# A change to a kernel

A Trainium2 kernel in raw Bass. Each change is traced through the code before it is run; then its result is given, and at the end why.

## The inputs

From the reference program:

~~~python
kernel_name = 'mk_adj_resnorm_d1_adj_r2_b3974e'
_drawn_inputs = setup_inputs
def setup_inputs(seed: int=0):
    np.random.seed(seed)
    _w = jnp.asarray
    def _rec_inputs():
        import jax
        import jax.numpy as jnp
        _gk = jax.random.key(seed)
        x = -0.0002928 + 1 * jax.random.normal(jax.random.fold_in(_gk, 1), (2048, 512), jnp.float32)
        _w = (1.0 + jnp.arange(2048, dtype=jnp.float32)) ** (-0.5)
        _w = _w / _w.mean()
        _pij = jnp.clip(0.00195312 * _w[:, None] * _w[None, :], 0.0, 1.0)
        _a = jax.random.uniform(jax.random.fold_in(_gk, 2), (2048, 2048)) < _pij
        _af = _a.astype(jnp.float32)
        adj = _af
        return (x, adj)
    x, adj = _rec_inputs()
    def _L0_gnn_setup():
        import jax, jax.numpy as jnp
        import numpy as np
        N = 2048
        D_IN = 512
        H = 16
        DH = D_IN // H
        ALPHA = 0.2
        MASK_VAL = -65500.0
        key = jax.random.key(seed)
        ks = jax.random.split(key, 7)
        x = jax.random.normal(ks[0], (N, D_IN), dtype=jnp.float32)
        adj = jax.random.randint(ks[1], (N, N), 0, 2).astype(jnp.float32)
        s = 1.0 / np.sqrt(D_IN)
        W_seq = jax.random.normal(ks[2], (D_IN, D_IN), dtype=jnp.float32) * s
        a1 = jax.random.normal(ks[3], (DH,), dtype=jnp.float32) / np.sqrt(DH)
        a2 = jax.random.normal(ks[4], (DH,), dtype=jnp.float32) / np.sqrt(DH)
        W_out = jax.random.normal(ks[5], (D_IN, D_IN), dtype=jnp.float32) * s
        b_out = jax.random.normal(ks[6], (D_IN,), dtype=jnp.float32) * 0.01
        return {'x': x, 'adj': adj, 'W_seq': W_seq, 'a1': a1, 'a2': a2, 'W_out': W_out, 'b_out': b_out}
    _L0_gnn_all = _L0_gnn_setup()
    _L0_gnn_in = {k: v for k, v in _L0_gnn_all.items() if k in ('W_seq', 'a1', 'a2', 'W_out', 'b_out')}
    del _L0_gnn_all
    return {'x': x, 'adj': adj, 'L0_gnn_W_seq': _L0_gnn_in['W_seq'], 'L0_gnn_a1': _L0_gnn_in['a1'], 'L0_gnn_a2': _L0_gnn_in['a2'], 'L0_gnn_W_out': _L0_gnn_in['W_out'], 'L0_gnn_b_out': _L0_gnn_in['b_out']}
def setup_inputs(seed=0):
    import zlib
    import numpy as np
    out = dict(_drawn_inputs(seed))
    spreads = {}
    factors = {'L0_gnn_b_out': 7.183}
    for name, (base, spread) in spreads.items():
        noise = np.random.default_rng([zlib.crc32(name.encode()), seed]).standard_normal(out[name].shape)
        drawn = base * np.exp(spread * noise) if base else spread * noise
        out[name] = jnp.asarray(drawn.astype(out[name].dtype))
    for name, factor in factors.items():
        out[name] = (out[name] * factor).astype(out[name].dtype)
    return out
~~~

## The kernel

This version passes the check below. Parts that the changes do not touch are left out, as marked.

~~~python
from contextlib import ExitStack
import concourse.bass as bass
from concourse import mybir
F32 = mybir.dt.float32
F16 = mybir.dt.float16
U32 = mybir.dt.uint32
I8 = mybir.dt.int8
F8 = mybir.dt.float8e4
ALU = mybir.AluOpType
ACT = mybir.ActivationFunctionType
AX = mybir.AxisListType
P = 128
N, D, H, DH = 2048, 512, 16, 32
NT = N // P
KT = D // P
SLOPE = 0.2
EPS = 1e-5
HW = DH + 1
VW = 2 * HW
LO = (2.0 ** 11, 1.0)
TOP = 2.0 ** 13
TINY = 2.0 ** -100
EDGE = 56.0
BASE = 64.0
RING = NT
GRP = 4
GROUPS = H // GRP
ITB = 3
BANKS = -(-NT // ITB)
FULL = NT // ITB * ITB
XS, STAGE = 6, 4
FIVE, SIX, SEVEN = (1, 4, 7, 10, 13), (1, 4, 6, 9, 11, 14), (1, 3, 6, 8, 10, 12, 14)
DVE_TILES = (SIX, SIX, SEVEN, SEVEN, SIX, SIX, SIX, FIVE, SIX, SIX, SIX, FIVE, SIX, SEVEN, SEVEN, SEVEN)
MID, MID_AT = (0,) + (2,) * (H - 1), 7
ROUNDS = (4, 4, 4, 4, 4, 4, 4, 4, 4, 4, 4, 4, 5, 5, 6, 0)
SPLITS = ((1, 2, 3), (4,), (5,), (6,), (7,), (8,), (9,), (10,), (11,), (12,), (13,), (14,), (15,), (), (), ())
SUMS_AT = (None, 1) + (4,) * (H - 2)
VALUES_AT = ((0, 5, 10),) + ((1,),) * (H - 1)
HIGH_AT = ((3, 8, 13),) + ((6,),) * (H - 1)
LOW_AT = ((5, 10, 14),) + ((9,),) * (H - 1)
ADJ_SUMS_AT = (None, 2) + (6,) * (H - 2)
FINISH_AT = (11, 12, 13)
LAST = 6
def round_range(h):
    first = sum(ROUNDS[:h])
    return range(first, first + ROUNDS[h])
def dve_count(h, jt):
    return sum(len(DVE_TILES[k]) for k in range(h)) + sum(j in DVE_TILES[h] for j in range(jt + 1))
def act_count(h, jt):
    return NT * h + jt + 1 - dve_count(h, jt)
def gat_kernel(nc, x, adj, W_seq, a1, a2, W_out, b_out, out):
    with ExitStack() as ctx:
        def sb(name, shape, dt):
            return ctx.enter_context(nc.sbuf_tensor(name, shape, dt))
        def sem(name):
            return ctx.enter_context(nc.semaphore(name))
        adj8 = sb("adj8", [P, NT, N], I8)
        Vp = sb("Vp", [P, H, NT, 2, VW], F16)
        acc = sb("acc", [P, NT, H * HW], F32)
# ... lines 60 to 66 left out
        vsc = sb("vsc", [P, H], F32)
        seq = acc[:].rearrange("p t (h c) -> p t h c", c=HW)
# ... lines 69 to 73 left out
        WC = half + H
        flat = Vp[:].rearrange("p h t s c -> p (h t s c)")
        HV = NT * 2 * VW
# ... lines 77 to 84 left out
        E = tring[:, NT - 1, :].bitcast(F32).rearrange("p (t s h) -> p t s h", t=NT, s=2)
# ... lines 86 to 92 left out
        Wo_sb = abc[:, 0, :].rearrange("p (k n) -> p k n", k=KT)
        free = flat.bitcast(F32)
        def pair(k):
            return free[:, 2 * k * D:2 * (k + 1) * D].rearrange("p (r n) -> p r n", r=2)
        xr, hT, zt, et, yt, ot = (pair(k) for k in range(6))
        HID = 4
        hid = free[:, 18 * D:(18 + HID) * D].rearrange("p (r n) -> p r n", r=HID)
        bout = free[:, 14 * D:15 * D]
        rden = free[:, 15 * D:15 * D + NT * H].rearrange("p (t h) -> p t h", t=NT)
        stats = free[:, 16 * D:16 * D + 12].rearrange("p (r c) -> p r c", r=2)
        mv = free[:, 16 * D + 12:16 * D + 16].rearrange("p (r c) -> p r c", r=2)
        rstd = free[:, 16 * D + 16:16 * D + 18]
        shift = free[:, 16 * D + 20:16 * D + 22]
        idl = free[:, 17 * D:17 * D + P]
        mhalf = free[:, 16 * D + 18:16 * D + 19]
        sums = ctx.enter_context(nc.psum_tensor("sums", [P, BANKS, 512], F32))
        bank = [sums[:, k, :] for k in range(BANKS)]
        bank += [ctx.enter_context(nc.psum_tensor(f"bank{k}", [P, 512], F32))[:] for k in range(BANKS, 8)]
        turned_a = (bank[0], bank[0], bank[1], bank[4])
        spread_a = (bank[2], bank[0], bank[1], bank[4])
        scratch = nc.dram_tensor("a_rows", [H, N], F32, kind="Internal")
# ... lines 114 to 132 left out
        bank0_done, low_copied, joined = sem("bank0_done"), sem("low_copied"), sem("joined")
        adj_done, adj_copied, fin_step = sem("adj_done"), sem("adj_copied"), sem("fin_step")
        wo_loaded, bout_loaded = sem("wo_loaded"), sem("bout_loaded")
        xr_loaded = [sem("xr_loaded0"), sem("xr_loaded1")]
        stored = [sem("stored0"), sem("stored1")]
        den_inv, rden_ready, mhalf_set = sem("den_inv"), sem("rden_ready"), sem("mhalf_set")
        hid_ready, h_turned, h_copied, z_made = (sem(s) for s in ("hid_ready", "h_turned", "h_copied", "z_made"))
        shift_ready, out_last = sem("shift_ready"), sem("out_last")
        z_ready, zneg_ready, e_ready, elu_ready, y_ready = (sem(s) for s in ("z_ready", "zneg_ready", "e_ready", "elu_ready", "y_ready"))
        stats_ready, mv_ready, v_eps, rstd_ready, out_ready = (sem(s) for s in ("stats_ready", "mv_ready", "v_eps", "rstd_ready", "out_ready"))
        block = ctx.enter_context(nc.Block())
        x_n = x.rearrange("(q p s) d -> q s p d", p=P, s=2)
        out_n = out.rearrange("(q p s) d -> q s p d", p=P, s=2)
        adj_n = adj.rearrange("(q p s) n -> q s p n", p=P, s=2)
        def x_t(t):
            return x_n[t // 2, t % 2]
        def slot(jt):
            return tring[:, jt, :]
        def slot_free(eng, h, jt):
            if h > 0:
                eng.wait_ge(t_free, NT * (h - 1) + jt + 1)
            else:
                eng.wait_ge(adj_turned, NT)
        def row(h):
            return abc[:, h % 2, :]
        def row_loaded(eng, h):
            if h == 0:
                eng.wait_ge(row0_copied, 4)
            else:
                eng.wait_ge(abc_loaded[h % 2], 16 * ((h + 1) // 2))
        @block.sync
        def _(sp):
            def load_x(t):
                if t >= XS:
                    sp.wait_ge(x_turned, t - XS + 1)
                sp.dma_start(xs[:, t % XS, :], x_t(t)).then_inc(x_loaded[t % XS], 16)
            def load_adj(t):
                if t >= STAGE:
                    sp.wait_ge(adj_cast, t - STAGE + 1)
                sp.dma_start(stage[:, t % STAGE, :], adj_n[t // 2, t % 2]).then_inc(adj_loaded[t % STAGE], 16)
            load_x(0)
            for r, a in enumerate((a1, a2)):
                sp.dma_start(a12_row[:, r * DH:(r + 1) * DH], a.rearrange("(o d) -> o d", o=1)).then_inc(a12_loaded, 16)
            for k in range(KT):
                sp.dma_start(Wx[:, k, :, 0:half], W_seq[k * P:(k + 1) * P, :].rearrange("p (s c) -> p s c", s=2)).then_inc(w_loaded[k], 16)
            for t in range(1, XS - 2):
                load_x(t)
            for t in range(NT):
                load_adj(t)
                if t + XS - 2 < NT:
                    load_x(t + XS - 2)
            for c in range(4):
                sp.wait_ge(a_copied, c + 1)
                sp.dma_start(scratch[:, c * 512:(c + 1) * 512], aT[:, c * 512:(c + 1) * 512]).then_inc(a_stored[c], 16)
            for c in range(4):
                sp.wait_ge(a_stored[c], 16)
            sp.wait_ge(row0_spread, 4)
            for h in range(1, H):
                if h == 1:
                    sp.wait_ge(seq_made, NT)
                if h >= 2:
                    sp.wait_ge(t_ready, NT * (h - 1))
                sp.dma_start(row(h), scratch[h:h + 1, :].partition_broadcast(P)).then_inc(abc_loaded[h % 2], 16)
            sp.wait_ge(t_ready, NT * (H - 1))
            sp.dma_start(Wo_sb, W_out.rearrange("(k p) n -> p k n", p=P)).then_inc(wo_loaded, 16)
            sp.wait_ge(t_free, NT * (H - 2))
            sp.dma_start(bout, b_out.rearrange("(o d) -> o d", o=1).partition_broadcast(P)).then_inc(bout_loaded, 16)
            for i in range(NT + 2):
                r = i % 2
                if i < NT:
                    if i >= 2:
                        sp.wait_ge(y_ready, i - 1)
                    sp.dma_start(xr[:, r, :], x_t(i)).then_inc(xr_loaded[r], 16)
                if i >= 2:
                    if i <= NT:
                        sp.wait_ge(out_ready, i - 1)
                    else:
                        sp.wait_ge(out_last, 1)
                    sp.dma_start(out_n[(i - 2) // 2, i % 2], ot[:, r, :]).then_inc(stored[r], 16)
            for q in range(2):
                sp.wait_ge(stored[q], 16 * NT // 2)
        @block.tensor
        def _(pe):
            pe.wait_ge(ident, 2)
            def turn_x(t):
                r = t % 2
                pe.wait_ge(x_loaded[t % XS], 16 * (t // XS + 1))
                if t >= 2:
                    pe.wait_ge(x_copied, t - 1)
                for k in range(KT):
                    mm = pe.transpose(bank[r][:, k * P:(k + 1) * P], xs[:, t % XS, k * P:(k + 1) * P], idf)
                mm.then_inc(x_turned, 1)
            def project(t):
                r = t % 2
                pe.wait_ge(x_copied, t + 1)
                if t >= 2:
                    pe.wait_ge(seq_copied, t - 1)
                for k in range(KT):
                    if t == 0:
                        pe.wait_ge(wa_ready, 2 * k + 2)
                    for s in range(2):
                        mm = pe.matmul(bank[2 + 2 * s + r][:, 0:WC], xT[:, r, k * P:(k + 1) * P], Wx[:, k, s, :],
                                       start=(k == 0), stop=(k == KT - 1))
                mm.then_inc(seq_made, 1)
            def turn_adj(it):
                r = it % 2
                pe.wait_ge(adj_fixed, it + 1)
                if it >= 2:
                    pe.wait_ge(adj_ready[r], it // 2)
                for q in range(NT // 2):
                    mm = pe.transpose(bank[6 + r].bitcast(F16)[:, q * P:(q + 1) * P],
                                      tring[:, it, 2 * q * P:2 * (q + 1) * P].bitcast(F16), idh)
                mm.then_inc(adj_turned, 1)
            def turn_a(tiles):
                for t in tiles:
                    mm = pe.transpose(turned_a[t // 4][0:H, t % 4 * P:(t % 4 + 1) * P], ab[:, t, 0:H], idf)
                    if t % 4 == 3:
                        mm.then_inc(a_turned, 1)
            pe.wait_ge(ones_set, 1)
            pe.wait_ge(a12_loaded, 32)
            pe.matmul(bank[5][:, 0:2 * DH], ones[0:1, :], a12_row, start=True, stop=True).then_inc(a12_spread, 1)
            turn_x(0)
            for t in range(NT - 2):
# ... lines 256 to 269 left out
            def spread_row0(c):
                pe.wait_ge(a_copied, c + 1)
                pe.matmul(spread_a[c], ones[0:1, :], aT[0:1, c * 512:(c + 1) * 512], start=True, stop=True).then_inc(row0_spread, 1)
# ... lines 273 to 290 left out
            def mask_products(h, jt, tiles):
                for it in tiles:
                    b, c = it // ITB, it % ITB
                    mm = pe.matmul(bank[b][:, c * 2 * VW:(c + 1) * 2 * VW],
                                   slot(jt)[:, it * P:(it + 1) * P].bitcast(F8), Vp[:, h, jt, :, :],
                                   start=(jt == 0 and c == 0), stop=(jt == NT - 1), skip_group_check=True)
                return mm
            def adj_products(s):
                it, g = s % NT, s // NT
                pe.wait_ge(v_ready, GRP * (g + 1) + 1)
                if s >= 2:
                    pe.wait_ge(adj_copied, s - 1)
                for jt in range(NT):
                    for part in range(2):
                        mm = pe.matmul(bank[6 + s % 2][:, 0:GRP * HW], adj8[:, jt, it * P:(it + 1) * P].bitcast(F8),
                                       Vp[:, GRP * g:GRP * (g + 1), jt, part, HW:VW],
                                       start=(jt == 0 and part == 0), stop=(jt == NT - 1 and part == 1))
                mm.then_inc(adj_done, 1)
            for h in range(H):
                pe.wait_ge(v_ready, h + 2 if h > 0 else 1)
                if h > 0:
                    pe.wait_ge(joined, h)
                for jt in range(NT if h < H - 1 else NT - LAST):
                    if h == 0 and jt == NT // 2:
# ... lines 315 to 320 left out
                if h == H - 1:
                    for b in range(BANKS):
# ... lines 323 to 326 left out
                        if b == 0:
                            mm.then_inc(bank0_done, 1)
                    mm.then_inc(t_free, LAST)
                for s in round_range(h)[MID[h]:]:
                    adj_products(s)
# ... lines 332 to 334 left out
            for i in range(NT + 1):
                if i < NT:
# ... lines 337 to 339 left out
                    for k in range(KT):
                        mm = pe.transpose(bank[6 + i % 2][:, k * P:(k + 1) * P], hid[:, i % HID, k * P:(k + 1) * P], idl)
                    mm.then_inc(h_turned, 1)
                if i >= 1:
                    q = (i - 1) % 2
                    pe.wait_ge(h_copied, i)
                    if i <= 2:
                        pe.wait_ge(joined, H + i - 1)
                    else:
                        pe.wait_ge(z_ready, i - 2)
                    for k in range(KT):
                        mm = pe.matmul(bank[q], hT[:, q, k * P:(k + 1) * P], Wo_sb[:, k, :],
                                       start=(k == 0), stop=(k == KT - 1))
                    mm.then_inc(z_made, 1)
        @block.scalar
        def _(act):
            def copy_x(t):
                r = t % 2
                act.wait_ge(x_turned, t + 1)
                if t >= 2:
                    act.wait_ge(seq_made, t - 1)
                act.copy(xT[:, r, :], bank[r]).then_inc(x_copied, 1)
            def cast_adj(it):
                r = it % 2
                act.wait_ge(adj_loaded[it % STAGE], 16 * (it // STAGE + 1))
                if it >= 2:
                    act.wait_ge(noedge_set, it - 1)
                act.activation(tring[:, it, :], stage[:, it % STAGE, :], ACT.Copy, bias=BASE, scale=EDGE,
                               accum_out=deg[:, r:r + 1]).then_inc(adj_cast, 1)
            def copy_adj(it):
                act.wait_ge(adj_turned, it + 1)
                turned = bank[7].bitcast(I8).rearrange("p (q i s) -> p q s i", q=NT // 2, s=2)
                act.activation(adj8[:].rearrange("p (q s) n -> p q s n", s=2)[:, :, :, it * P:(it + 1) * P],
                               turned, ACT.Copy, bias=-BASE).then_inc(adj_ready[1], 1)
            def copy_a(c):
                act.wait_ge(a_turned, c + 1)
                act.copy(aT[:, c * 512:(c + 1) * 512], turned_a[c][0:H, :]).then_inc(a_copied, 1)
            def copy_row0(c):
                act.wait_ge(row0_spread, c + 1)
                act.copy(row(0)[:, c * 512:(c + 1) * 512], spread_a[c]).then_inc(row0_copied, 1)
# ... lines 380 to 396 left out
            for n, heads in enumerate((slice(0, 1), slice(1, H))):
                act.wait_ge(e_in, n + 1)
                act.activation(E[:, :, 1, heads], E[:, :, 0, heads], ACT.Exp, scale=-SLOPE).then_inc(e_out, 1)
                act.wait_ge(e_out, 2 * n + 1)
                act.activation(E[:, :, 0, heads], E[:, :, 0, heads], ACT.Exp, scale=-1.0).then_inc(e_out, 1)
            def split_high(k, tiles=slice(0, NT)):
                act.wait_ge(xp_made, k + 2 if k > 0 else tiles.stop // (NT // 2))
                for s in range(2):
                    high = act.activation(Vp[:, k, tiles, 0, s * HW:(s + 1) * HW], xp[:, tiles, s, :], ACT.Copy, scale=1.0 / LO[s])
                high.then_inc(high_made, 1)
            def copy_adj_sums(s):
                it, g = s % NT, s // NT
                act.wait_ge(adj_done, s + 1)
                act.activation(acc[:, it, GRP * HW * g:GRP * HW * (g + 1)], bank[6 + s % 2][:, 0:GRP * HW],
                               ACT.Copy).then_inc(adj_copied, 1)
            def by_bank(tiles):
                return sums[:, tiles.start // ITB:tiles.stop // ITB, 0:ITB * 2 * VW].rearrange("p b (c w) -> p b c w", c=ITB)
            def copy_low(tiles):
                for s in range(2):
                    if tiles.stop <= FULL:
                        into = low[:, tiles, s * HW:(s + 1) * HW].rearrange("p (b c) w -> p b c w", c=ITB)
                        made = by_bank(tiles)[:, :, :, VW + s * HW:VW + (s + 1) * HW]
                    else:
                        into, made = low[:, FULL, s * HW:(s + 1) * HW], bank[BANKS - 1][:, VW + s * HW:VW + (s + 1) * HW]
                    copied = act.activation(into, made, ACT.Copy, scale=1.0 / LO[s])
                return copied
            for h in range(H):
                row_loaded(act, h)
                among, behind = ([], []) if h == 0 else (list(round_range(h - 1)[:MID[h - 1]]), list(round_range(h - 1)[MID[h - 1]:]))
                for jt in range(NT):
                    if jt not in DVE_TILES[h]:
# ... lines 428 to 430 left out
                        act.activation(slot(jt), row(h), ACT.Sign, bias=ab[:, jt, H + h:H + h + 1],
                                       scale=-1.0).then_inc(u_ready, 1)
                    if h == 0 and jt == 0:
                        split_high(0, slice(0, NT // 2))
                        split_high(0, slice(NT // 2, NT))
                    if h == 0 and jt == 3:
                        act.wait_ge(r_in, 1)
                        act.activation(ab[:, :, 0:H], ab[:, :, 0:H], ACT.Exp, scale=SLOPE - 1.0).then_inc(r_out, 1)
                    if h > 0 and jt < ADJ_SUMS_AT[h] and among:
                        copy_adj_sums(among.pop(0))
                    if h > 0 and jt == SUMS_AT[h]:
                        act.wait_ge(joined, h - 1)
                        act.wait_ge(t_free, NT * h)
                        copy_low(slice(0, FULL))
                        copy_low(slice(FULL, NT)).then_inc(low_copied, 1)
                    if h > 0 and jt >= ADJ_SUMS_AT[h] and behind:
                        copy_adj_sums(behind.pop(0))
                    for k, at in zip(SPLITS[h], HIGH_AT[h]):
                        if jt == at:
                            split_high(k)
            act.wait_ge(joined, H - 1)
            act.wait_ge(bank0_done, 1)
            copy_low(slice(0, ITB)).then_inc(low_copied, 1)
            act.wait_ge(t_free, NT * H)
            copy_low(slice(ITB, FULL))
            copy_low(slice(FULL, NT)).then_inc(low_copied, 1)
            def turn_hidden(i):
                act.wait_ge(h_turned, i + 1)
                if i >= 2:
                    act.wait_ge(z_made, i - 1)
                act.copy(hT[:, i % 2, :], bank[6 + i % 2]).then_inc(h_copied, 1)
            turn_hidden(0)
            turn_hidden(1)
            for i in range(NT):
                r, q = i % 2, (i - 1) % 2
                act.wait_ge(z_ready, i + 1)
                if i >= 2:
                    act.wait_ge(elu_ready, i - 1)
                act.activation(et[:, r, :], zt[:, r, :], ACT.Relu, scale=-1.0).then_inc(zneg_ready, 1)
                act.wait_ge(zneg_ready, i + 1)
                act.activation(et[:, r, :], et[:, r, :], ACT.Exp, scale=-1.0).then_inc(e_ready, 1)
                if i + 2 < NT:
                    turn_hidden(i + 2)
                if i >= 1:
                    act.wait_ge(shift_ready, i)
                    if i >= 3:
                        act.wait_ge(stored[q], 16 * ((i - 1) // 2))
                    act.activation(ot[:, q, :], yt[:, q, :], ACT.Identity, bias=shift[:, q:q + 1],
                                   scale=rstd[:, q:q + 1]).then_inc(out_ready, 1)
        @block.vector
        def _(dve):
            dve.memset(ones, 1.0).then_inc(ones_set, 1)
            dve.wait_ge(a12_spread, 1)
            dve.tensor_copy(a12, bank[5][:, 0:2 * DH]).then_inc(a12_copied, 1)
            dve.wait_ge(a12_copied, 1)
            for k in range(KT):
                dve.wait_ge(w_loaded[k], 16)
                dve.tensor_tensor(wtmp[0][:, k].rearrange("p (s h) d -> p s h d", s=2),
                                  Wx[:, k, :, 0:half].rearrange("p s (h d) -> p s h d", d=DH),
                                  a12[:, 0:DH].unsqueeze(1).unsqueeze(1).to_broadcast([P, 2, H // 2, DH]), ALU.mult).then_inc(wa_prod[0], 1)
                for r in range(2):
                    dve.wait_ge(wa_prod[r], k + 1)
                    dve.tensor_reduce(Wx[:, k, r, half:WC], wtmp[r][:, k], AX.X, ALU.add).then_inc(wa_ready, 1)
            def fix_adj(it):
                r, rows = it % 2, tring[:, it, :].bitcast(U32)
                dve.wait_ge(adj_cast, it + 1)
                dve.tensor_scalar(noedge[:, 4 * r:4 * r + 4], deg[:, r:r + 1].to_broadcast([P, 4]), N * BASE, EDGE,
                                  ALU.is_equal, ALU.mult).then_inc(noedge_set, 1)
                dve.wait_ge(noedge_set, it + 1)
                dve.tensor_tensor(rows, rows, noedge[:, 4 * r:4 * r + 4].bitcast(U32).to_broadcast([P, N // 4]),
                                  ALU.bitwise_or).then_inc(adj_fixed, 1)
            def copy_ab(t):
                r = t % 2
                dve.wait_ge(seq_made, t + 1)
                dve.tensor_copy(ab[:, t, 0:H], bank[2 + r][:, half:WC])
                dve.tensor_scalar(ab[:, t, H:2 * H], bank[4 + r][:, half:WC], -1.0, None, ALU.mult).then_inc(ab_copied, 1)
                for s in range(2):
                    dve.tensor_reduce(nbs[:, t, s * H // 2:(s + 1) * H // 2],
                                      bank[2 + 2 * s + r][:, 0:half].rearrange("p (h d) -> p h d", d=DH), AX.X, ALU.max,
                                      apply_absolute_value=True).then_inc(mx_part, 1)
            def copy_seq(t):
                for s in range(2):
                    copied = dve.tensor_copy(seq[:, t, s * H // 2:(s + 1) * H // 2, 0:DH],
                                             bank[2 + 2 * s + t % 2][:, 0:half].rearrange("p (h d) -> p h d", d=DH))
                copied.then_inc(seq_copied, 1)
            def largest(c):
                dve.wait_ge(ab_copied, 4 * c + 4)
                dve.wait_ge(mx_part, 8 * c + 8 + 2 * c)
                dve.tensor_reduce(mxc[:, c, 0:H], ab[:, 4 * c:4 * c + 4, H:2 * H].rearrange("p t h -> p h t"), AX.X, ALU.min,
                                  negate=True).then_inc(mx_part, 1)
                dve.tensor_reduce(mxc[:, c, H:2 * H], nbs[:, 4 * c:4 * c + 4].rearrange("p t h -> p h t"), AX.X,
                                  ALU.max).then_inc(mx_part, 1)
            def copy_adj(it):
                dve.wait_ge(adj_turned, it + 1)
                turned = bank[6].bitcast(I8).rearrange("p (q i s) -> p q s i", q=NT // 2, s=2)
                dve.tensor_scalar(adj8[:].rearrange("p (q s) n -> p q s n", s=2)[:, :, :, it * P:(it + 1) * P],
                                  turned, -BASE, None, ALU.add).then_inc(adj_ready[0], 1)
            fix_adj(0)
            for t in range(NT):
# ... lines 530 to 554 left out
            dve.wait_ge(vsc_step, 2)
            dve.reciprocal(vinv, vsc[:]).then_inc(vsc_step, 1)
            dve.wait_ge(vsc_step, 3)
            dve.tensor_scalar(vinv, vinv, TOP, None, ALU.mult).then_inc(vsc_step, 1)
            dve.wait_ge(vsc_step, 4)
            def scale_factors(n, heads):
                dve.wait_ge(e_out, 2 * n + 2)
                for s in range(2):
                    dve.scalar_tensor_tensor(out=Es[:, :, s, heads], in0=E[:, :, s, heads], scalar=LO[s],
                                             in1=vinv[:, heads].unsqueeze(1).to_broadcast([P, NT, heads.stop - heads.start]),
                                             op0=ALU.mult, op1=ALU.mult).then_inc(e_scaled, 1)
            scale_factors(0, slice(0, 1))
            dve.wait_ge(e_scaled, 2)
            dve.wait_ge(scales_set, 1)
            dve.wait_ge(seq_copied, NT)
            def values(k, tiles=slice(0, NT)):
                n = tiles.stop - tiles.start
                dve.tensor_tensor(xp[:, tiles], seq[:, tiles, k, :].unsqueeze(2).to_broadcast([P, n, 2, HW]),
                                  Es[:, tiles, :, k:k + 1].to_broadcast([P, n, 2, HW]), ALU.mult).then_inc(xp_made, 1)
            def split_low(k, tiles=slice(0, NT)):
                dve.wait_ge(high_made, k + 2 if k > 0 else tiles.stop // (NT // 2))
                for s in range(2):
                    low = dve.scalar_tensor_tensor(out=Vp[:, k, tiles, 1, s * HW:(s + 1) * HW],
                                                   in0=Vp[:, k, tiles, 0, s * HW:(s + 1) * HW], scalar=-LO[s],
                                                   in1=xp[:, tiles, s, :], op0=ALU.mult, op1=ALU.add)
                low.then_inc(v_ready, 1)
            def join(h, tiles):
                into, lo = cab[:, h % GRP, tiles, :], low[:, tiles, :]
                if tiles.stop <= FULL:
                    high = sums[:, tiles.start // ITB:tiles.stop // ITB, 0:ITB * 2 * VW].rearrange("p b (c w) -> p b c w", c=ITB)[:, :, :, 0:VW]
                    into, lo = (t.rearrange("p (b c) w -> p b c w", c=ITB) for t in (into, lo))
                else:
                    high, into, lo = bank[BANKS - 1][:, 0:VW], cab[:, h % GRP, FULL, :], low[:, FULL, :]
                return dve.tensor_tensor(into, lo, high, ALU.add)
            def finish(step, first, n, done, tiles=slice(0, NT)):
                nt, k = tiles.stop - tiles.start, first % GRP
                part = [cab[:, k:k + n, tiles, s * HW:(s + 1) * HW].rearrange("p h t c -> p t h c") for s in range(2)]
                acc_h, R = seq[:, tiles, first:first + n, :], ab[:, tiles, first:first + n]
                if step == 0:
                    dve.wait_ge(adj_copied, NT * (first // GRP + 1))
                    dve.tensor_tensor(acc_h, acc_h, part[1], ALU.subtract).then_inc(fin_step, 1)
                if step == 1:
                    dve.wait_ge(r_out, 1)
                    dve.wait_ge(fin_step, 3 * done + 1)
                    dve.tensor_tensor(acc_h, acc_h, R.unsqueeze(3).to_broadcast([P, nt, n, HW]), ALU.mult).then_inc(fin_step, 1)
                if step == 2:
                    dve.wait_ge(fin_step, 3 * done + 2)
                    dve.tensor_tensor(acc_h, acc_h, part[0], ALU.add).then_inc(fin_step, 1)
            for q in range(2):
                values(0, slice(q * NT // 2, (q + 1) * NT // 2))
            for h in range(H):
                row_loaded(dve, h)
                def compare(jt):
                    slot_free(dve, h, jt)
                    dve.tensor_scalar(slot(jt), row(h), ab[:, jt, H + h:H + h + 1], -1.0,
                                      ALU.is_gt, ALU.mult).then_inc(above, 1)
                for jt in range(NT):
                    if jt + 1 in DVE_TILES[h]:
# ... lines 613 to 622 left out
                    if h == 0 and jt == 0:
                        split_low(0, slice(0, NT // 2))
                        split_low(0, slice(NT // 2, NT))
                        scale_factors(1, slice(1, H))
                        dve.wait_ge(e_scaled, 4)
                        dve.wait_ge(scales_set, 2)
                        dve.wait_ge(a_turned, 4)
                        dve.tensor_tensor(ab[:, :, 0:H], ab[:, :, 0:H], Mrow, ALU.add).then_inc(r_sum, 1)
                        dve.wait_ge(r_sum, 1)
                        dve.tensor_scalar(ab[:, :, 0:H], ab[:, :, 0:H], 0.0, None, ALU.max).then_inc(r_in, 1)
                    if h > 0 and jt == SUMS_AT[h]:
                        dve.wait_ge(low_copied, h)
                        if h > GRP:
                            dve.wait_ge(fin_step, 3 * (h - GRP))
                        join(h - 1, slice(0, FULL))
                        join(h - 1, slice(FULL, NT)).then_inc(joined, 1)
                    for k, at in zip(SPLITS[h], LOW_AT[h]):
                        if jt == at:
                            split_low(k)
                    for k, at in zip(SPLITS[h], VALUES_AT[h]):
                        if jt == at:
                            dve.wait_ge(v_ready, k + 1)
                            values(k)
                    if h >= GRP and jt in FINISH_AT:
                        finish(FINISH_AT.index(jt), h - GRP, 1, h - GRP)
            def hidden(i):
                if i >= HID:
                    dve.wait_ge(h_turned, i - HID + 1)
                dve.tensor_tensor(hid[:, i % HID, :].rearrange("p (h d) -> p h d", h=H), seq[:, i, :, 0:DH],
                                  rden[:, i, :].unsqueeze(2).to_broadcast([P, H, DH]), ALU.mult).then_inc(hid_ready, 1)
            for part, tiles in enumerate((slice(0, ITB), slice(ITB, NT))):
                done = H - GRP + 2 * part
                dve.wait_ge(joined, H - 1)
                for step in range(3):
                    finish(step, H - GRP, GRP - 1, done, tiles)
                dve.wait_ge(low_copied, H + part)
                if part == 0:
                    join(H - 1, tiles).then_inc(joined, 1)
                else:
                    join(H - 1, slice(ITB, FULL))
                    join(H - 1, slice(FULL, NT)).then_inc(joined, 1)
                dve.wait_ge(joined, H + part)
                for step in range(3):
                    finish(step, H - 1, 1, done + 1, tiles)
                dve.wait_ge(fin_step, 3 * (done + 2))
                dve.reciprocal(rden[:, tiles], seq[:, tiles, :, DH]).then_inc(den_inv, 1)
                dve.wait_ge(den_inv, 1 + part)
                dve.tensor_tensor(rden[:, tiles], rden[:, tiles], vsc[:].unsqueeze(1).to_broadcast([P, tiles.stop - tiles.start, H]),
                                  ALU.mult).then_inc(rden_ready, 1)
                dve.wait_ge(rden_ready, 1 + part)
                if part == 0:
                    for i in range(ITB):
                        hidden(i)
            dve.wait_ge(bout_loaded, 16)
            def statistics(i):
                r = i % 2
                dve.wait_ge(y_ready, i + 1)
                dve.bn_stats(stats[:, r, :], yt[:, r, :]).then_inc(stats_ready, 1)
                dve.wait_ge(stats_ready, i + 1)
                if i >= 2:
                    dve.wait_ge(shift_ready, i - 1)
                dve.bn_aggr(mv[:, r, :], stats[:, r, :]).then_inc(mv_ready, 1)
            for i in range(NT):
                r = i % 2
                dve.wait_ge(z_made, i + 1)
                dve.tensor_tensor(zt[:, r, :], bank[r], bout, ALU.add).then_inc(z_ready, 1)
                if i > 0:
                    statistics(i - 1)
                if i + ITB < NT:
                    hidden(i + ITB)
                dve.wait_ge(e_ready, i + 1)
                if i >= 2:
                    dve.wait_ge(out_ready, i - 1)
                dve.scalar_tensor_tensor(out=yt[:, r, :], in0=zt[:, r, :], scalar=0.0, in1=et[:, r, :],
                                         op0=ALU.max, op1=ALU.add).then_inc(elu_ready, 1)
                dve.wait_ge(elu_ready, i + 1)
                dve.wait_ge(xr_loaded[r], 16 * (i // 2 + 1))
                dve.scalar_tensor_tensor(out=yt[:, r, :], in0=yt[:, r, :], scalar=-1.0, in1=xr[:, r, :],
                                         op0=ALU.add, op1=ALU.add).then_inc(y_ready, 1)
            statistics(NT - 1)
            r = (NT - 1) % 2
            dve.wait_ge(rstd_ready, NT)
            dve.wait_ge(stored[r], 16 * ((NT - 1) // 2))
            dve.tensor_scalar(ot[:, r, :], yt[:, r, :], mv[:, r, 0:1], rstd[:, r:r + 1],
                              ALU.subtract, ALU.mult).then_inc(out_last, 1)
        @block.gpsimd
        def _(pool):
            pool.memset(idf, 0.0).then_inc(ident0, 1)
            pool.memset(idh, 0.0).then_inc(ident0, 1)
            pool.wait_ge(ident0, 2)
            for t in (idf, idh):
                pool.affine_select(out=t, in_=t, compare_op=ALU.not_equal, fill=1.0, base=0,
                                   pattern=[[-1, P]], channel_multiplier=1).then_inc(ident, 1)
            pool.wait_ge(a12_copied, 1)
            for k in range(KT):
                pool.wait_ge(w_loaded[k], 16)
                pool.tensor_tensor(wtmp[1][:, k].rearrange("p (s h) d -> p s h d", s=2),
                                   Wx[:, k, :, 0:half].rearrange("p s (h d) -> p s h d", d=DH),
                                   a12[:, DH:2 * DH].unsqueeze(1).unsqueeze(1).to_broadcast([P, 2, H // 2, DH]), ALU.mult).then_inc(wa_prod[1], 1)
            pool.wait_ge(vsc_step, 2)
            pool.wait_ge(seq_copied, NT)
            for heads in (slice(0, 1), slice(1, H)):
                pool.tensor_copy(seq[:, :, heads, DH], vsc[:, heads].unsqueeze(1).to_broadcast([P, NT, heads.stop - heads.start])).then_inc(scales_set, 1)
            pool.wait_ge(t_free, NT * (H - 2))
            pool.memset(idl, 0.0).then_inc(ident_l, 1)
            pool.wait_ge(ident_l, 1)
            pool.affine_select(out=idl, in_=idl, compare_op=ALU.not_equal, fill=1.0, base=0,
                               pattern=[[-1, P]], channel_multiplier=1).then_inc(ident_l, 1)
            pool.memset(mhalf, -0.5).then_inc(mhalf_set, 1)
            def inverse_deviation(i):
                r = i % 2
                pool.wait_ge(mv_ready, i + 1)
                if i >= 2:
                    pool.wait_ge(out_ready, i - 1)
                pool.tensor_scalar(rstd[:, r:r + 1], mv[:, r, 1:2], EPS, None, ALU.add).then_inc(v_eps, 1)
                pool.wait_ge(v_eps, i + 1)
                pool.tensor_tensor(rstd[:, r:r + 1], rstd[:, r:r + 1], mhalf, ALU.pow).then_inc(rstd_ready, 1)
                if i < NT - 1:
                    pool.wait_ge(rstd_ready, i + 1)
                    pool.tensor_scalar(shift[:, r:r + 1], mv[:, r, 0:1], rstd[:, r:r + 1], -1.0, ALU.mult, ALU.mult).then_inc(shift_ready, 1)
            pool.wait_ge(mhalf_set, 1)
            for i in range(NT):
                inverse_deviation(i)
_INS = ["x", "adj", "L0_gnn_W_seq", "L0_gnn_a1", "L0_gnn_a2", "L0_gnn_W_out", "L0_gnn_b_out"]
def kernel(**inputs):
    import numpy as _np
    import concourse.bacc as _bacc
    from concourse import mybir as _mybir
    from concourse.bass_utils import run_bass_kernel_spmd as _run
    nc = _bacc.Bacc("TRN2", target_bir_lowering=False, num_devices=1)
    arrays, args = {}, []
    for name in _INS:
        a = _np.ascontiguousarray(inputs[name])
        arrays[f"in_{name}_dram"] = a
        args.append(nc.dram_tensor(f"in_{name}_dram", a.shape, _mybir.dt.from_np(a.dtype), kind="ExternalInput").ap())
    args.append(nc.dram_tensor("out_0_dram", (N, D), F32, kind="ExternalOutput").ap())
# ... lines 759 to 762 left out
~~~

## The check

Each version is built for the chip and then run in the instruction-level simulator with its race detector on. The run must end, and the outputs must be finite and agree with the reference within bounds. A version can fail by a data race, a semaphore race, a deadlock, NaN or inf, wrong values, a read of memory that it has not written, or a refusal by the build. The simulator fills memory that was never written with NaN and refuses most reads of bytes that still belong to an earlier tile.

## Change 1, to the kernel above

~~~diff
--- before.py
+++ after.py
@@ -30,7 +30,7 @@
 FULL = NT // ITB * ITB
 XS, STAGE = 6, 4
 FIVE, SIX, SEVEN = (1, 4, 7, 10, 13), (1, 4, 6, 9, 11, 14), (1, 3, 6, 8, 10, 12, 14)
-DVE_TILES = (SIX, SIX, SEVEN, SEVEN, SIX, SIX, SIX, FIVE, SIX, SIX, SIX, FIVE, SIX, SEVEN, SEVEN, SEVEN)
+DVE_TILES = (SIX, SIX, SEVEN, SEVEN, SIX, SIX, SIX, FIVE, SIX, SIX, SIX, FIVE, SIX, SEVEN, SEVEN, FIVE)
 MID, MID_AT = (0,) + (2,) * (H - 1), 7
 ROUNDS = (4, 4, 4, 4, 4, 4, 4, 4, 4, 4, 4, 4, 5, 5, 6, 0)
 SPLITS = ((1, 2, 3), (4,), (5,), (6,), (7,), (8,), (9,), (10,), (11,), (12,), (13,), (14,), (15,), (), (), ())
@@ -40,7 +40,8 @@
 LOW_AT = ((5, 10, 14),) + ((9,),) * (H - 1)
 ADJ_SUMS_AT = (None, 2) + (6,) * (H - 2)
 FINISH_AT = (11, 12, 13)
-LAST = 6
+THREE_AT = (8, 10, 12)
+LAST = 4
 def round_range(h):
     first = sum(ROUNDS[:h])
     return range(first, first + ROUNDS[h])
@@ -99,7 +100,7 @@
         hid = free[:, 18 * D:(18 + HID) * D].rearrange("p (r n) -> p r n", r=HID)
         bout = free[:, 14 * D:15 * D]
         rden = free[:, 15 * D:15 * D + NT * H].rearrange("p (t h) -> p t h", t=NT)
-        stats = free[:, 16 * D:16 * D + 12].rearrange("p (r c) -> p r c", r=2)
+        stats = free[:, 16 * D + 32:16 * D + 56].rearrange("p (r c) -> p r c", r=2)
         mv = free[:, 16 * D + 12:16 * D + 16].rearrange("p (r c) -> p r c", r=2)
         rstd = free[:, 16 * D + 16:16 * D + 18]
         shift = free[:, 16 * D + 20:16 * D + 22]
@@ -146,6 +147,10 @@
         adj_n = adj.rearrange("(q p s) n -> q s p n", p=P, s=2)
         def x_t(t):
             return x_n[t // 2, t % 2]
+        def column_parts(i, q):
+            if i < NT - 1:
+                return ((slice(0, D), bank[q]),)
+            return (slice(0, D // 2), bank[q][:, 0:D // 2]), (slice(D // 2, D), bank[2][:, 0:D // 2])
         def slot(jt):
             return tring[:, jt, :]
         def slot_free(eng, h, jt):
@@ -207,7 +212,7 @@
                     if i <= NT:
                         sp.wait_ge(out_ready, i - 1)
                     else:
-                        sp.wait_ge(out_last, 1)
+                        sp.wait_ge(out_last, 2)
                     sp.dma_start(out_n[(i - 2) // 2, i % 2], ot[:, r, :]).then_inc(stored[r], 16)
             for q in range(2):
                 sp.wait_ge(stored[q], 16 * NT // 2)
@@ -347,10 +352,11 @@
                         pe.wait_ge(joined, H + i - 1)
                     else:
                         pe.wait_ge(z_ready, i - 2)
-                    for k in range(KT):
-                        mm = pe.matmul(bank[q], hT[:, q, k * P:(k + 1) * P], Wo_sb[:, k, :],
-                                       start=(k == 0), stop=(k == KT - 1))
-                    mm.then_inc(z_made, 1)
+                    for c, into in column_parts(i - 1, q):
+                        for k in range(KT):
+                            mm = pe.matmul(into, hT[:, q, k * P:(k + 1) * P], Wo_sb[:, k, c],
+                                           start=(k == 0), stop=(k == KT - 1))
+                        mm.then_inc(z_made, 1)
         @block.scalar
         def _(act):
             def copy_x(t):
@@ -463,12 +469,13 @@
             turn_hidden(1)
             for i in range(NT):
                 r, q = i % 2, (i - 1) % 2
-                act.wait_ge(z_ready, i + 1)
                 if i >= 2:
                     act.wait_ge(elu_ready, i - 1)
-                act.activation(et[:, r, :], zt[:, r, :], ACT.Relu, scale=-1.0).then_inc(zneg_ready, 1)
-                act.wait_ge(zneg_ready, i + 1)
-                act.activation(et[:, r, :], et[:, r, :], ACT.Exp, scale=-1.0).then_inc(e_ready, 1)
+                for n, (c, _) in enumerate(column_parts(i, r)):
+                    act.wait_ge(z_ready, i + 1 + n)
+                    act.activation(et[:, r, c], zt[:, r, c], ACT.Relu, scale=-1.0).then_inc(zneg_ready, 1)
+                    act.wait_ge(zneg_ready, i + 1 + n)
+                    act.activation(et[:, r, c], et[:, r, c], ACT.Exp, scale=-1.0).then_inc(e_ready, 1)
                 if i + 2 < NT:
                     turn_hidden(i + 2)
                 if i >= 1:
@@ -477,6 +484,10 @@
                         act.wait_ge(stored[q], 16 * ((i - 1) // 2))
                     act.activation(ot[:, q, :], yt[:, q, :], ACT.Identity, bias=shift[:, q:q + 1],
                                    scale=rstd[:, q:q + 1]).then_inc(out_ready, 1)
+            r, c = (NT - 1) % 2, slice(D // 2, D)
+            act.wait_ge(shift_ready, NT)
+            act.wait_ge(stored[r], 16 * ((NT - 1) // 2))
+            act.activation(ot[:, r, c], yt[:, r, c], ACT.Identity, bias=shift[:, r:r + 1], scale=rstd[:, r:r + 1]).then_inc(out_last, 1)
         @block.vector
         def _(dve):
             dve.memset(ones, 1.0).then_inc(ones_set, 1)
@@ -600,6 +611,12 @@
                 if step == 2:
                     dve.wait_ge(fin_step, 3 * done + 2)
                     dve.tensor_tensor(acc_h, acc_h, part[0], ALU.add).then_inc(fin_step, 1)
+            def inverse(n, tiles, heads):
+                dve.reciprocal(rden[:, tiles, heads], seq[:, tiles, heads, DH]).then_inc(den_inv, 1)
+                dve.wait_ge(den_inv, n + 1)
+                dve.tensor_tensor(rden[:, tiles, heads], rden[:, tiles, heads],
+                                  vsc[:, heads].unsqueeze(1).to_broadcast([P, tiles.stop - tiles.start, heads.stop - heads.start]),
+                                  ALU.mult).then_inc(rden_ready, 1)
             for q in range(2):
                 values(0, slice(q * NT // 2, (q + 1) * NT // 2))
             for h in range(H):
@@ -630,6 +647,10 @@
                         dve.tensor_tensor(ab[:, :, 0:H], ab[:, :, 0:H], Mrow, ALU.add).then_inc(r_sum, 1)
                         dve.wait_ge(r_sum, 1)
                         dve.tensor_scalar(ab[:, :, 0:H], ab[:, :, 0:H], 0.0, None, ALU.max).then_inc(r_in, 1)
+                    if h == H - 1 and jt == SUMS_AT[h]:
+                        for step in range(3):
+                            finish(step, h - GRP, 1, h - GRP)
+                        inverse(0, slice(0, NT), slice(0, H - GRP))
                     if h > 0 and jt == SUMS_AT[h]:
                         dve.wait_ge(low_copied, h)
                         if h > GRP:
@@ -643,18 +664,17 @@
                         if jt == at:
                             dve.wait_ge(v_ready, k + 1)
                             values(k)
-                    if h >= GRP and jt in FINISH_AT:
+                    if GRP <= h < H - 1 and jt in FINISH_AT:
                         finish(FINISH_AT.index(jt), h - GRP, 1, h - GRP)
+                    if h == H - 1 and jt in THREE_AT:
+                        finish(THREE_AT.index(jt), H - GRP, GRP - 1, H - GRP)
             def hidden(i):
                 if i >= HID:
                     dve.wait_ge(h_turned, i - HID + 1)
                 dve.tensor_tensor(hid[:, i % HID, :].rearrange("p (h d) -> p h d", h=H), seq[:, i, :, 0:DH],
                                   rden[:, i, :].unsqueeze(2).to_broadcast([P, H, DH]), ALU.mult).then_inc(hid_ready, 1)
             for part, tiles in enumerate((slice(0, ITB), slice(ITB, NT))):
-                done = H - GRP + 2 * part
-                dve.wait_ge(joined, H - 1)
-                for step in range(3):
-                    finish(step, H - GRP, GRP - 1, done, tiles)
+                done = H - GRP + 1 + part
                 dve.wait_ge(low_copied, H + part)
                 if part == 0:
                     join(H - 1, tiles).then_inc(joined, 1)
@@ -663,47 +683,57 @@
                     join(H - 1, slice(FULL, NT)).then_inc(joined, 1)
                 dve.wait_ge(joined, H + part)
                 for step in range(3):
-                    finish(step, H - 1, 1, done + 1, tiles)
-                dve.wait_ge(fin_step, 3 * (done + 2))
-                dve.reciprocal(rden[:, tiles], seq[:, tiles, :, DH]).then_inc(den_inv, 1)
-                dve.wait_ge(den_inv, 1 + part)
-                dve.tensor_tensor(rden[:, tiles], rden[:, tiles], vsc[:].unsqueeze(1).to_broadcast([P, tiles.stop - tiles.start, H]),
-                                  ALU.mult).then_inc(rden_ready, 1)
-                dve.wait_ge(rden_ready, 1 + part)
+                    finish(step, H - 1, 1, done, tiles)
+                dve.wait_ge(fin_step, 3 * (done + 1))
+                inverse(1 + part, tiles, slice(H - GRP, H))
+                dve.wait_ge(rden_ready, 2 + part)
                 if part == 0:
                     for i in range(ITB):
                         hidden(i)
             dve.wait_ge(bout_loaded, 16)
+            def bias(i, c, made, n):
+                dve.wait_ge(z_made, n)
+                dve.tensor_tensor(zt[:, i % 2, c], made, bout[:, c], ALU.add).then_inc(z_ready, 1)
+            def elu(i, c, n):
+                r = i % 2
+                dve.wait_ge(e_ready, n)
+                if i >= 2:
+                    dve.wait_ge(out_ready, i - 1)
+                dve.scalar_tensor_tensor(out=yt[:, r, c], in0=zt[:, r, c], scalar=0.0, in1=et[:, r, c],
+                                         op0=ALU.max, op1=ALU.add).then_inc(elu_ready, 1)
+                dve.wait_ge(elu_ready, n)
+                dve.wait_ge(xr_loaded[r], 16 * (i // 2 + 1))
+                dve.scalar_tensor_tensor(out=yt[:, r, c], in0=yt[:, r, c], scalar=-1.0, in1=xr[:, r, c],
+                                         op0=ALU.add, op1=ALU.add).then_inc(y_ready, 1)
             def statistics(i):
                 r = i % 2
                 dve.wait_ge(y_ready, i + 1)
-                dve.bn_stats(stats[:, r, :], yt[:, r, :]).then_inc(stats_ready, 1)
+                dve.bn_stats(stats[:, r, 0:6], yt[:, r, :]).then_inc(stats_ready, 1)
                 dve.wait_ge(stats_ready, i + 1)
                 if i >= 2:
                     dve.wait_ge(shift_ready, i - 1)
-                dve.bn_aggr(mv[:, r, :], stats[:, r, :]).then_inc(mv_ready, 1)
-            for i in range(NT):
-                r = i % 2
-                dve.wait_ge(z_made, i + 1)
-                dve.tensor_tensor(zt[:, r, :], bank[r], bout, ALU.add).then_inc(z_ready, 1)
+                dve.bn_aggr(mv[:, r, :], stats[:, r, 0:6]).then_inc(mv_ready, 1)
+            for i in range(NT - 1):
+                bias(i, slice(0, D), bank[i % 2], i + 1)
                 if i > 0:
                     statistics(i - 1)
                 if i + ITB < NT:
                     hidden(i + ITB)
-                dve.wait_ge(e_ready, i + 1)
-                if i >= 2:
-                    dve.wait_ge(out_ready, i - 1)
-                dve.scalar_tensor_tensor(out=yt[:, r, :], in0=zt[:, r, :], scalar=0.0, in1=et[:, r, :],
-                                         op0=ALU.max, op1=ALU.add).then_inc(elu_ready, 1)
-                dve.wait_ge(elu_ready, i + 1)
-                dve.wait_ge(xr_loaded[r], 16 * (i // 2 + 1))
-                dve.scalar_tensor_tensor(out=yt[:, r, :], in0=yt[:, r, :], scalar=-1.0, in1=xr[:, r, :],
-                                         op0=ALU.add, op1=ALU.add).then_inc(y_ready, 1)
-            statistics(NT - 1)
-            r = (NT - 1) % 2
+                elu(i, slice(0, D), i + 1)
+            i, r = NT - 1, (NT - 1) % 2
+            (left, made0), (right, made1) = column_parts(i, r)
+            bias(i, left, made0, NT)
+            statistics(i - 1)
+            bias(i, right, made1, NT + 1)
+            for n, c in enumerate((left, right)):
+                elu(i, c, NT + n)
+                dve.wait_ge(y_ready, NT + n)
+                dve.bn_stats(stats[:, r, 6 * n:6 * (n + 1)], yt[:, r, c]).then_inc(stats_ready, 1)
+            dve.wait_ge(stats_ready, NT + 1)
+            dve.bn_aggr(mv[:, r, :], stats[:, r, :]).then_inc(mv_ready, 1)
             dve.wait_ge(rstd_ready, NT)
             dve.wait_ge(stored[r], 16 * ((NT - 1) // 2))
-            dve.tensor_scalar(ot[:, r, :], yt[:, r, :], mv[:, r, 0:1], rstd[:, r:r + 1],
+            dve.tensor_scalar(ot[:, r, left], yt[:, r, left], mv[:, r, 0:1], rstd[:, r:r + 1],
                               ALU.subtract, ALU.mult).then_inc(out_last, 1)
         @block.gpsimd
         def _(pool):
@@ -737,9 +767,8 @@
                 pool.tensor_scalar(rstd[:, r:r + 1], mv[:, r, 1:2], EPS, None, ALU.add).then_inc(v_eps, 1)
                 pool.wait_ge(v_eps, i + 1)
                 pool.tensor_tensor(rstd[:, r:r + 1], rstd[:, r:r + 1], mhalf, ALU.pow).then_inc(rstd_ready, 1)
-                if i < NT - 1:
-                    pool.wait_ge(rstd_ready, i + 1)
-                    pool.tensor_scalar(shift[:, r:r + 1], mv[:, r, 0:1], rstd[:, r:r + 1], -1.0, ALU.mult, ALU.mult).then_inc(shift_ready, 1)
+                pool.wait_ge(rstd_ready, i + 1)
+                pool.tensor_scalar(shift[:, r:r + 1], mv[:, r, 0:1], rstd[:, r:r + 1], -1.0, ALU.mult, ALU.mult).then_inc(shift_ready, 1)
             pool.wait_ge(mhalf_set, 1)
             for i in range(NT):
                 inverse_deviation(i)
~~~

### Trace

1. The hunks, in order.
- `DVE_TILES[15]` goes from SEVEN to FIVE; `dve_count` and `act_count` change for head 15.
- `THREE_AT = (8, 10, 12)` is new; `LAST` goes from 6 to 4, which touches the PE tail and `t_free`.
- `stats` moves to `16*D+32 : 16*D+56`, 12 columns per row.
- `column_parts` splits tile 15 into `bank[q][:, 0:256]` and `bank[2][:, 0:256]`.
- SP: the last store waits for `out_last` 2.
- PE: matmuls run per part, with one `z_made` increment per part.
- ACT: Relu and Exp run per part (`z_ready`, `zneg_ready`, `e_ready`).
- ACT: a new write of the right half of `ot[:, 1]` (`shift_ready`, `stored`, `out_last`).
- DVE: `inverse` is new (`rden`, `seq[..., DH]`, `den_inv`, `rden_ready`).
- DVE, h=15, jt=4: finish of head 11, then `inverse(0, ...)` over heads 0..11.
- DVE: finish of heads 12..14 moves to h=15, jt 8, 10, 12.
- DVE tail: the finish of three heads and `dve.wait_ge(joined, H - 1)` are removed; `done` is renumbered.
- DVE: `bias`, `elu`, two `bn_stats` halves, and the left half of `ot`.
- Pool: `shift` is also made for i=15.

2. `DVE_TILES` and `LAST`. The counts are computed from the tuple, so both engines' waits follow it. `t_free` in head 15: the loop covers `NT - LAST` = 12 tiles, then `then_inc(t_free, LAST)` adds 4, giving 16·16 = 256 = `NT * H`, which ACT waits for. The per-tile waits of that tail are left out (partly left out: kernel).

3. `stats` placement, in floats past `16*D`: `mv` 12..16, `rstd` 16..18, `mhalf` 18..19, `shift` 20..22, new `stats` 32..56, `idl` from 512. Nothing overlaps.

4. The new block at h=15, `SUMS_AT[15]` = 4. It calls `finish(step, 11, 1, 11)` for steps 0, 1, 2.
- Heads 0..10 finished in h=4..14, so `fin_step` reaches 33.
- Step 0 waits `adj_copied` ≥ 16·(11//4+1) = 48 and increments to 34.
- Step 1 waits `3*11+1` = 34 and increments to 35.
- Step 2 waits 35, runs `dve.tensor_tensor(acc_h, acc_h, part[0], ALU.add)` and increments to 36 on completion.
- In step 2, `acc_h = seq[:, 0:16, 11:12, :]`, all `HW` = 33 columns, so column `DH` = 32 of head 11 is written for all 16 tiles.

5. The next DVE instruction is the first line of `inverse(0, slice(0, NT), slice(0, 12))`: `dve.reciprocal(rden[:, tiles, heads], seq[:, tiles, heads, DH])`. It reads `seq[:, 0:16, 0:12, 32]`. Heads 0..11 include head 11. Is there a wait between the write of step 4 and this read?
- `inverse` begins directly with the reciprocal; its only wait, `den_inv`, comes after.
- The caller has no line between the `finish` loop and `inverse(0, ...)`.
- `dve.wait_ge(fin_step, 3 * (h - GRP))` stands in the following block, after the reciprocal, and asks for 33, not 36.
- The tail puts `dve.wait_ge(fin_step, 3 * (done + 1))` before `inverse(1 + part, ...)`; this call has no such line.
- The Trainium skill, "VectorE: DVE Perf Modes", states that the drain after a DVE op does not make a same-engine read-after-write safe: an op directly following its producer without a semaphore was measured reading stale values.
- The write of `seq[:, :, 11, 32]` and its read by the reciprocal are adjacent on DVE with no semaphore. This is an unordered read-after-write, present on every schedule.

6. Does the early `rden` write hit live `Vp`? `rden` covers floats 15·512 = 7680 to 7936 of `free`. One head of `Vp` holds 16·2·66 = 2112 fp16 values, or 1056 floats; 7680/1056 = 7.27 and 7936/1056 = 7.52, so head 7. Its readers on PE are `mask_products(7, ...)` and `adj_products` of group 1 (s 16..31). DVE has just waited `adj_copied` ≥ 48, which follows `adj_done` 48 on PE, and it earlier waited `low_copied` 14, behind `t_free`. Those readers are complete.

7. The join right after, `join(14)`, writes `cab[:, 14 % 4 = 2]`, last read by head 10's finish; `fin_step` ≥ 33 covers it. Head 11 reads slot 3, joined at h=12; the instruction that incremented `joined` was waited on through ACT's `joined` 12 and `low_copied` 13.

8. `finish(step, 12, 3, 12)` at jt 8, 10, 12 reads `cab` slots 0..2. `join(14)` wrote slot 2 at jt=4 and raised `joined` to 15.
- The removed `dve.wait_ge(joined, H - 1)` stood before this read. Step 0 now waits only `adj_copied` ≥ 64.
- Rounds 58..63 come from `round_range(14)`: `among` = 58, 59 and `behind` = 60..63, copied by ACT at jt 6..9 of h=15. ACT's only earlier `joined` wait is `h - 1` = 14, so count 64 does not prove `joined` 15.
- DVE instructions between jt 4 and 8 are partly in lines 613 to 622, which are left out. On the printed lines this is a second possible unordered read.
- Counts: step 0 increments to 37, step 1 waits 37, step 2 waits 38, ending at 39. Step 0 writes heads 12..14 only. PE issues rounds 60..63 at the end of h=14, so no cycle shows here.

9. Tail counts.
- part 0: `done` = 13. `joined` 16 is waited. Step 0 reaches 40 = 3·13+1, the end is 42 = 3·14. `inverse(1)` waits `den_inv` 2, then `rden_ready` 2.
- part 1: `done` = 14, values 43..45, `den_inv` 3, `rden_ready` 3.
- `join(15)` writes slot 3, read by head 11's finish; `fin_step` waits of 37 and 38 lie between. All counts are reachable.

10. Tile 15 in halves.
- PE at i=16, q=1, waits `h_copied` 16 and `z_ready` 14, and raises `z_made` to 16, then 17.
- `bank[2]` was last read by `join(15)` and `copy_low`; `z_ready` 14 follows `joined` 17 and `low_copied` 17. The halves sit in banks 1 and 2, so DVE reading the left half does not share a bank with the right matmuls.
- `bias` waits 16 and 17; ACT waits `z_ready` and `zneg_ready` 16 and 17; `elu` waits `e_ready` and `elu_ready` 16 and 17.
- `stats_ready`: 15 from tiles 0..14, then 16 and 17; `bn_aggr` waits `NT + 1` = 17 and reads all 12 columns of row 1, both written. Equal halves of 256 aggregate to the same mean and variance.
- `mv[:, 1]` was last read for tile 13; `elu` waited `out_ready` 14, which follows `shift_ready` 14.
- Pool raises `shift_ready` to 16. ACT waits 16 and `stored[1]` 112. `out_last` gets one increment from each engine, and SP waits for the full 2.

11. Weighing. The read-after-write in step 5 is certain on every schedule and comes first, at h=15, jt=4 on DVE. The dropped `joined` wait of step 8 is possible and later. The semaphore totals close, so no deadlock is expected. The forecast is a data race on `seq[:, :, 11, DH]` between the last add of `finish` and the reciprocal in `inverse(0, ...)`.

Verdict before the run: it fails with a data race (chance of passing: 5 in 100).

### Result

The version failed with a data race.

~~~text
RaceCondition: Single-core race (core 0)
READ(acc) without proper synchronization with prior op WRITE(acc) which is DVE instruction #628, but this READ is only synchronized with DVE instructions through #627.
Prior Instruction I-9546 : DVE TensorTensor wait:S[fin_step]>=35 out=[dt.float32@acc_set+363:[[8448, 128], [528, 16], [1, 33]]] in=[dt.float32@acc_set+363:[[8448, 128], [528, 16], [1, 33]], dt.float32@cab_set+3168:[[4224, 128], [66, 16], [1, 33]]] op=AluOpType.add  update:S[fin_step]++1
Current Instruction I-9547 : DVE Reciprocal out=[dt.float32@Vp_set+7680:[[16896, 128], [16, 16], [1, 12]]] in=[dt.float32@acc_set+32:[[8448, 128], [528, 16], [33, 12]]]  update:S[den_inv]++1
~~~

## Trying a fix

Step 5 found this: I-9546, the add raising `fin_step` from 35, is write #628; the `Reciprocal` I-9547 is synchronized only through #627. A wait for 36 before `inverse(0, ...)` is needed. Step 8's dropped `joined` wait is the same slip, and is restored at `THREE_AT`.

~~~diff
--- before.py
+++ after.py
@@ -651,4 +651,5 @@
                         for step in range(3):
                             finish(step, h - GRP, 1, h - GRP)
+                        dve.wait_ge(fin_step, 3 * (h - GRP + 1))
                         inverse(0, slice(0, NT), slice(0, H - GRP))
                     if h > 0 and jt == SUMS_AT[h]:
@@ -668,4 +669,5 @@
                         finish(FINISH_AT.index(jt), h - GRP, 1, h - GRP)
                     if h == H - 1 and jt in THREE_AT:
+                        dve.wait_ge(joined, H - 1)
                         finish(THREE_AT.index(jt), H - GRP, GRP - 1, H - GRP)
             def hidden(i):
~~~

Head 11's three steps end at 36, so the new wait holds the reciprocal until the last add has landed. `join(14)` at jt 4 raises `joined` to 15 before jt 8, so the restored wait is reachable and orders the reads of `cab`. Both producers precede their waits on DVE, and no count changes. The remaining risk is a fault later in the split tail, or in the left-out PE lines around `LAST`, hidden by this first message. Chance of passing: 85 in 100.

The patched version passed the check.

The run confirms the waits together; the patched version was not run on a chip. The `fin_step` wait cures the reported fault. The cause calls the `joined` wait "the same slip", but whether it is needed rests on the left-out lines 613 to 622, so that was a guess. It may add more order than needed. The change is kept whole, and the printed tail already waits before its `inverse` calls.

## Why change 1 failed

Queue order on DVE does not make a read-after-write safe; the reader must stand behind an explicit drain or a wait, direct or through another engine, for a count posted on completion by the writer or by a later DVE compute instruction. The rule comes from the message and the Trainium skill, "VectorE: DVE Perf Modes". Before the change, `dve.wait_ge(fin_step, 3 * (done + 2))` protected the reciprocal. The skill measured such stale reads on trn2; whether this access pattern gives a stale denominator there is not run.

The trace in hindsight. Step 5 decided it, on the counts of step 4. Step 2 and part of step 8 rested on left-out lines. The claim in step 10 that equal halves aggregate correctly had no cited source; the patched version's values agree with the reference within the check's bounds. Step 8's second suspect, the `cab` read at `THREE_AT`, drew no report of its own: the first run stopped earlier, and the patched version already had the `joined` wait.

To carry over. When a change moves an operation, or wraps it in a helper and calls it from a new place, check that each call stands behind a wait or an explicit drain that proves the last writer of its input complete. For a DVE writer, that count may be posted by the writer itself or by a later DVE compute instruction. A wait that stays outside the helper, here on `fin_step`, does not travel with it.
